# Rescheduling the routing work and the low half of the next tokens on the Vector engine in the norm steps

A Trainium2 kernel in raw Bass, reviewed for correctness before it was run.

## The reference

~~~python
import numpy as np
import jax
import jax.numpy as jnp
def _softmax(x, axis=-1):
    return jax.nn.softmax(x, axis=axis)
def _gelu(x):
    return jax.nn.gelu(x, approximate=True)
def _silu(x):
    return jax.nn.silu(x)
def _sigmoid(x):
    return jax.nn.sigmoid(x)
def _layernorm(x, axis=-1, eps=1e-05):
    m = jnp.mean(x, axis=axis, keepdims=True)
    v = jnp.var(x, axis=axis, keepdims=True)
    return (x - m) / jnp.sqrt(v + eps)
def _scatter_add(tgt, idx, src, axis=0):
    return tgt.at[idx].add(src)
def _segment_sum(src, seg, n):
    return jax.ops.segment_sum(src, seg, n)
kernel_name = 'mk_prb_d1_jaxref_r4_bec8d0'
def setup_inputs(seed: int=0):
    np.random.seed(seed)
    _w = jnp.asarray
    def _L0_attn_setup():
        import jax, jax.numpy as jnp
        from jax import lax
        import numpy as np
        DIM = 256
        H = 8
        DK = 128
        DV = 64
        GATE_NORM = 16.0
        def _gla(x, Wq, Wk, Wv, Wo, Wg, bg, Wog):
            B, S, D = x.shape
            q = (x @ Wq).reshape(B, S, H, DK)
            k = (x @ Wk).reshape(B, S, H, DK) * DK ** (-0.5)
            v = (x @ Wv).reshape(B, S, H, DV)
            alpha = jax.nn.sigmoid((x @ Wg + bg) / GATE_NORM)
            def step(state, inp):
                qt, kt, vt, at = inp
                state = at[..., None, None] * state + kt[..., None] * vt[:, :, None, :]
                out_t = jnp.einsum('bhk,bhkv->bhv', qt, state)
                return (state, out_t)
            state0 = jnp.zeros((B, H, DK, DV), x.dtype)
            xs = (jnp.moveaxis(q, 1, 0), jnp.moveaxis(k, 1, 0), jnp.moveaxis(v, 1, 0), jnp.moveaxis(alpha, 1, 0))
            _, outs = lax.scan(step, state0, xs)
            out = jnp.moveaxis(outs, 0, 1).reshape(B, S, H * DV)
            og = jax.nn.sigmoid(x @ Wog)
            return out * og @ Wo
        key = jax.random.key(seed)
        ks = jax.random.split(key, 8)
        B, S = (2, 1024)
        def xavier(k, shape, gain=1.0):
            fan_in, fan_out = (shape[0], shape[1])
            lim = gain * np.sqrt(6.0 / (fan_in + fan_out))
            return jax.random.uniform(k, shape, jnp.float32, -lim, lim)
        g = 2 ** (-2.5)
        return {'x': jax.random.normal(ks[0], (B, S, DIM), jnp.float32), 'Wq': xavier(ks[1], (DIM, H * DK), g), 'Wk': xavier(ks[2], (DIM, H * DK), g), 'Wv': xavier(ks[3], (DIM, H * DV), g), 'Wo': xavier(ks[4], (H * DV, DIM)), 'Wg': xavier(ks[5], (DIM, H)), 'bg': jnp.zeros((H,), jnp.float32), 'Wog': xavier(ks[6], (DIM, H * DV))}
    _L0_attn_in = _L0_attn_setup()
    def _L0_ffn_setup():
        import jax, jax.numpy as jnp
        import numpy as np
        B, S, H, I = (2, 512, 256, 128)
        E, K, G, TG = (64, 8, 8, 4)
        SCALE = 2.5
        CAP = 256
        key = jax.random.key(seed)
        ks = jax.random.split(key, 6)
        hidden_states = jax.random.normal(ks[0], (B, S, H), jnp.float32)
        gate_w = jax.random.normal(ks[1], (E, H), jnp.float32) * 0.02
        gate_bias = jax.random.normal(ks[2], (E,), jnp.float32) * 0.02
        w_gate = jax.random.normal(ks[3], (E, H, I), jnp.float32) * (1.0 / np.sqrt(H))
        w_up = jax.random.normal(ks[4], (E, H, I), jnp.float32) * (1.0 / np.sqrt(H))
        w_down = jax.random.normal(ks[5], (E, I, H), jnp.float32) * (1.0 / np.sqrt(I))
        return {'hidden_states': hidden_states, 'gate_w': gate_w, 'gate_bias': gate_bias, 'w_gate': w_gate, 'w_up': w_up, 'w_down': w_down}
    _L0_ffn_in = _L0_ffn_setup()
    _d = {'L0_attn_x': _L0_attn_in['x'], 'L0_attn_Wq': _L0_attn_in['Wq'], 'L0_attn_Wk': _L0_attn_in['Wk'], 'L0_attn_Wv': _L0_attn_in['Wv'], 'L0_attn_Wo': _L0_attn_in['Wo'], 'L0_attn_Wg': _L0_attn_in['Wg'], 'L0_attn_bg': _L0_attn_in['bg'], 'L0_attn_Wog': _L0_attn_in['Wog'], 'L0_ffn_gate_w': _L0_ffn_in['gate_w'], 'L0_ffn_gate_bias': _L0_ffn_in['gate_bias'], 'L0_ffn_w_gate': _L0_ffn_in['w_gate'], 'L0_ffn_w_up': _L0_ffn_in['w_up'], 'L0_ffn_w_down': _L0_ffn_in['w_down']}
    _x0 = _d['L0_attn_x']
    _d['L0_attn_x'] = jax.random.normal(jax.random.fold_in(jax.random.key(seed), 1), (4, 2048, 256), dtype=_x0.dtype)
    del _x0
    return _d
def reference(L0_attn_x, L0_attn_Wq, L0_attn_Wk, L0_attn_Wv, L0_attn_Wo, L0_attn_Wg, L0_attn_bg, L0_attn_Wog, L0_ffn_gate_w, L0_ffn_gate_bias, L0_ffn_w_gate, L0_ffn_w_up, L0_ffn_w_down):
    def _L0_attn_ref(x, Wq, Wk, Wv, Wo, Wg, bg, Wog):
        import jax, jax.numpy as jnp
        from jax import lax
        import numpy as np
        DIM = 256
        H = 8
        DK = 128
        DV = 64
        GATE_NORM = 16.0
        def _gla(x, Wq, Wk, Wv, Wo, Wg, bg, Wog):
            B, S, D = x.shape
            q = (x @ Wq).reshape(B, S, H, DK)
            k = (x @ Wk).reshape(B, S, H, DK) * DK ** (-0.5)
            v = (x @ Wv).reshape(B, S, H, DV)
            alpha = jax.nn.sigmoid((x @ Wg + bg) / GATE_NORM)
            def step(state, inp):
                qt, kt, vt, at = inp
                state = at[..., None, None] * state + kt[..., None] * vt[:, :, None, :]
                out_t = jnp.einsum('bhk,bhkv->bhv', qt, state)
                return (state, out_t)
            state0 = jnp.zeros((B, H, DK, DV), x.dtype)
            xs = (jnp.moveaxis(q, 1, 0), jnp.moveaxis(k, 1, 0), jnp.moveaxis(v, 1, 0), jnp.moveaxis(alpha, 1, 0))
            _, outs = lax.scan(step, state0, xs)
            out = jnp.moveaxis(outs, 0, 1).reshape(B, S, H * DV)
            og = jax.nn.sigmoid(x @ Wog)
            return out * og @ Wo
        return _gla(x, Wq, Wk, Wv, Wo, Wg, bg, Wog)
    def _L0_ffn_ref(hidden_states, gate_w, gate_bias, w_gate, w_up, w_down):
        import jax, jax.numpy as jnp
        import numpy as np
        B, S, H, I = (2, 512, 256, 128)
        E, K, G, TG = (64, 8, 8, 4)
        SCALE = 2.5
        CAP = 256
        b, s, h = hidden_states.shape
        x = hidden_states.reshape(-1, h)
        n = x.shape[0]
        logits = x.astype(jnp.float32) @ gate_w.astype(jnp.float32).T
        scores = jax.nn.sigmoid(logits)
        sfc = scores + gate_bias[None, :]
        group_scores = jax.lax.top_k(sfc.reshape(n, G, E // G), 2)[0].sum(-1)
        gidx = jax.lax.top_k(group_scores, TG)[1]
        gmask = jnp.zeros((n, G), bool).at[jnp.arange(n)[:, None], gidx].set(True)
        smask = jnp.repeat(gmask, E // G, axis=1)
        tmp = jnp.where(smask, sfc, -jnp.inf)
        topk_idx = jax.lax.top_k(tmp, K)[1]
        topk_w = jnp.take_along_axis(scores, topk_idx, axis=1)
        topk_w = topk_w / (topk_w.sum(-1, keepdims=True) + 1e-20)
        topk_w = topk_w * SCALE
        e = topk_idx.reshape(-1)
        token = jnp.repeat(jnp.arange(n), K)
        oh = jax.nn.one_hot(e, E, dtype=jnp.int32)
        pos = jnp.take_along_axis(jnp.cumsum(oh, 0) - 1, e[:, None], 1)[:, 0]
        valid = pos < CAP
        pos_c = jnp.where(valid, pos, CAP)
        buf = jnp.zeros((E, CAP + 1, h), x.dtype).at[e, pos_c].set(x[token])[:, :CAP]
        g = jnp.einsum('ech,ehi->eci', buf, w_gate)
        u = jnp.einsum('ech,ehi->eci', buf, w_up)
        y = jnp.einsum('eci,eih->ech', jax.nn.silu(g) * u, w_down)
        y_slots = y[e, jnp.minimum(pos, CAP - 1)]
        w_slot = topk_w.reshape(-1) * valid.astype(topk_w.dtype)
        out = jnp.zeros((n, h), jnp.float32).at[token].add(y_slots * w_slot[:, None])
        return out.reshape(b, s, h)
    x = L0_attn_x
    xn = _layernorm(x, axis=-1)
    x = x + _L0_attn_ref(xn, L0_attn_Wq, L0_attn_Wk, L0_attn_Wv, L0_attn_Wo, L0_attn_Wg, L0_attn_bg, L0_attn_Wog) + _L0_ffn_ref(xn, L0_ffn_gate_w, L0_ffn_gate_bias, L0_ffn_w_gate, L0_ffn_w_up, L0_ffn_w_down)
    return x
_drawn_inputs = setup_inputs
def setup_inputs(seed=0):
    import zlib
    import numpy as np
    out = dict(_drawn_inputs(seed))
    spreads = {'L0_attn_bg': (0.0, 0.8)}
    factors = {'L0_attn_Wq': 8.0,
     'L0_attn_Wk': 8.0,
     'L0_attn_Wv': 8.0,
     'L0_attn_Wo': 8.0,
     'L0_attn_Wg': 8.0,
     'L0_attn_Wog': 8.0}
    for name, (base, spread) in spreads.items():
        noise = np.random.default_rng([zlib.crc32(name.encode()), seed]).standard_normal(out[name].shape)
        drawn = base * np.exp(spread * noise) if base else spread * noise
        out[name] = jnp.asarray(drawn.astype(out[name].dtype))
    for name, factor in factors.items():
        out[name] = (out[name] * factor).astype(out[name].dtype)
    return out
~~~

## The kernel before

This version passed the check below.

Parts that the change does not touch are left out, as marked.

~~~python
from contextlib import ExitStack
import concourse.bass as bass
from concourse import mybir
F32 = mybir.dt.float32
BF16 = mybir.dt.bfloat16
F32R = mybir.dt.float32r
PARTS = ((0, 0), (0, 1), (1, 0))
U32 = mybir.dt.uint32
ALU = mybir.AluOpType
ACT = mybir.ActivationFunctionType
AX = mybir.AxisListType
P = 128
B, S, D = 4, 2048, 256
H, DK, DV = 8, 128, 64
HV = H * DV
KD = D // P
KO = HV // P
N = B * S
C = S // P
T = N // P
BP = B * P
PAIRS = H // 2
E, I, G, TG, K = 64, 128, 8, 4, 8
EG = E // G
CAP = 256
NHALF = CAP // P
SCALE_OUT = 2.5
GATE_NORM = 16.0
NR = E + H
XW = D + E
ROWS = N + CAP
BIG = 3.0e38
TAKEN = 3.3e38
STEP_E = H
STEP_N = 3
S_COUNT = (C - 1) // STEP_N
S_SLOTS = S_COUNT + 1
E0 = S_SLOTS + 1
E1 = E0 + E // STEP_E
DIRECT = E0 - 1
N_CONSTS = 5
HT = P // 2
TH = 2 * T
EB = 4
CB = 8
COUNT_AT = [(s, 2) for s in range(2, H + 1)] + [(H, 3)]
assert len(COUNT_AT) == E // CB
FOUR_AT = [(s, place) for s in range(1, H) for place in ((0, 4, 2) if s == 4 else (0, 2))] + [(H, 0)]
FOUR_AT.sort(key=lambda at: (at[0], (0, 1, 2, 4, 3).index(at[1])))
assert len(FOUR_AT) == E // EB
NORM_CHAIN = 3
ROUTE_LINKS = (7, 4, 3, 5)
ROUTE_CHAIN = sum(ROUTE_LINKS)
ROUTED_AT = ((1, 3), (4, 3), (H, 0))
ACROSS_AT = ((2, 1), (5, 1), (H, 3))
SCAN_LAG = 4
PE_WARM = 18
def at(c, per, k):
    return c * per + k
def build(nc, x_in, Wq, Wk, Wv, Wo, Wg, bg, Wog, gate_w, gate_bias, w_gate, w_up, w_down, out):
    with ExitStack() as ctx:
        def sb(name, shape, dt=F32):
            return ctx.enter_context(nc.sbuf_tensor(name, shape, dt))
        def sem(name):
            return ctx.enter_context(nc.semaphore(name))
        xT_dram = nc.dram_tensor("xT_dram", (C, P, KD * BP), F32).ap()
        table = nc.dram_tensor("table", (ROWS, XW), F32).ap()
        decay_dram = nc.dram_tensor("decay_dram", (C, 2, H * B, P), F32).ap()
        acc = nc.dram_tensor("acc", (ROWS, D), F32).ap()
        bank = [ctx.enter_context(nc.psum_tensor(f"bank{i}", [P, 512], F32)) for i in range(8)]
# ... lines 71 to 96 left out
        V = sb("V", [P, B, HV])
# ... lines 98 to 104 left out
        ARENA = 5120
# ... lines 106 to 243 left out
        def wait_apart(eng, semaphore, value):
# ... lines 245 to 247 left out
            eng.wait_ge(semaphore, value)
        def is_first(c):
            return isinstance(c, int) and c == 0
        def in_turns(kind):
            return kind in ("slots", "experts", "last")
        def tokens_bank(c, k):
            return bank[6] if is_first(c) and k == 1 else bank[7]
        def og_slots(kind):
            return (1, 3, 5, 8) if in_turns(kind) else (1, 3, 5, 7)
        turns = [("v", 0), ("q", 0), ("v", 1), ("k", 0), ("v", 2), ("v", 3)]
        for h in range(1, H + 1):
            turns += [("q", h)] if h < H else []
            turns += [("og", og_slots("experts").index(h))] if h in og_slots("experts") else []
            turns += [("k", h)] if h < H else []
        def bank_of(kind, what, i):
            if in_turns(kind):
                return bank[turns.index((what, i)) % 2]
            return bank[{"q": 0, "k": 1, "v": 4, "og": 4}[what]]
        def bank_free(eng, c, kind, what, i):
# ... lines 267 to 273 left out
            elif before == "og":
                eng.wait_ge(og_cp, 4 * c + k + 1)
            else:
                eng.wait_ge(qk_cp, at(c, 16, 2 * k + (before == "k") + 1))
        expert_bank = (bank[7], bank[4])
        def is_last(c):
            return isinstance(c, int) and c == C - 1
        def wait_past(eng, semaphore, value):
            if not isinstance(value, int) or value > 0:
                eng.wait_ge(semaphore, value)
        block = ctx.enter_context(nc.Block())
        @block.sync
        def _(sp):
# ... lines 287 to 291 left out
            def norm_io(c, more=False):
                sp.wait_ge(xn_ready, c + 1)
                if is_first(c):
                    sp.wait_ge(xn_dve, 1)
                sp.dma_start(tab_tiles[c][:, :, 0:D], xn).then_inc(xn_stored, 16)
                if is_first(c):
                    sp.wait_ge(xT_dve, 2)
                sp.wait_ge(xT_cp, 2 * (c + 1))
# ... lines 300 to 324 left out
            def load_addend(c, src):
                if not isinstance(c, int) or c > 1:
                    wait_apart(sp, wo_cp, 4 * (c - 1))
                if not isinstance(c, int) or 1 < c <= E0:
                    wait_apart(sp, res_out, 16 * (c - 1))
                sp.dma_start(addend[:, :, :], src).then_inc(add_in, 16)
# ... lines 331 to 337 left out
            def step(c, kind, more=True):
                first = isinstance(c, int) and c == 0
                ends = 8 if not isinstance(c, int) else 6
                load_decay(c, 3)
                if not first:
                    load_carry(c, 1)
                if kind == "norm":
                    norm_io(STEP_N * c + 1, more=True)
                if kind in ("norm", "lists") and not first:
                    store_res(c, acc_tiles[c - 1])
                if kind == "experts":
# ... lines 349 to 352 left out
                load_decay(c + 1, 0)
                if kind == "norm":
                    norm_io(STEP_N * c + 2, more=True)
                if kind == "experts":
# ... lines 357 to 360 left out
                load_decay(c + 1, 1)
                if kind == "norm" or kind == "lists" and c < S_SLOTS:
                    load_addend(c + 1, x_tiles[c])
                if kind == "experts":
# ... lines 365 to 369 left out
                load_decay(c + 1, 2)
                if kind == "norm":
                    norm_io(STEP_N * c + 3, more)
                if kind == "experts":
# ... lines 374 to 378 left out
            for p in range(3):
                load_decay(0, p)
            step(0, "norm")
            for b in range(B):
                sp.dma_start(acc_batch[b][DIRECT * P:S, :], x_in[b][DIRECT * P:S, :]).then_inc(init_acc, 16)
            step(1, "norm")
            with sp.Fori(2, S_COUNT - 1) as c:
                step(c, "norm")
            step(S_COUNT - 1, "norm", more=False)
            step(S_COUNT, "lists")
            step(S_SLOTS, "lists")
# ... lines 390 to 419 left out
        def _(pool):
# ... lines 421 to 462 left out
            def step(c):
                if not is_first(c):
                    weights_out(STEP_N * c)
                for n in range(1, STEP_N + 1):
# ... lines 467 to 495 left out
            def add_attention(c, e):
                pool.wait_ge(wo_cp, 4 * c)
                if e > 0:
                    pool.wait_ge(scattered, 16 * NHALF * e)
                else:
                    pool.wait_ge(init_acc, 16 * B)
                pool.dma_start(acc_tiles[c - 1], res[:, :, :], accum_op=ALU.add).then_inc(att_added, 16)
# ... lines 503 to 534 left out
        def _(pe):
# ... lines 536 to 543 left out
            def tokens_back(c, k):
                if k == 0:
                    pe.wait_ge(xn_ready, c + 1)
                    if is_first(c):
                        pe.wait_ge(xn_dve, 1)
                    wait_past(pe, aT_cp, c)
                elif not is_first(c):
                    pe.wait_ge(xT_cp, 2 * c + 1)
                for b in range(B):
                    last = tr(tokens_bank(c, k)[:, b * P:(b + 1) * P], xn[:, b, k * P:(k + 1) * P], ident[:, :])
                last.then_inc(xT_ps, 1)
            def router(c):
                pe.wait_ge(xT_cp, 2 * (c + 1))
                if is_first(c):
                    pe.wait_ge(xT_dve, 2)
                    pe.wait_ge(gwT_cp, 1)
# ... lines 560 to 634 left out
            def proj_og(c, kind, j):
# ... lines 636 to 638 left out
                elif j > 0:
                    pe.wait_ge(og_cp, 4 * c + j)
                else:
                    if is_first(c):
                        pe.wait_ge(w_split, 4)
                    pe.wait_ge(v_cp, 4 * c + 4)
# ... lines 645 to 665 left out
            def outputs(c, p):
                pe.wait_ge(a_cp, at(c, 8, 2 * p + 2))
                pe.wait_ge(v_cp, 4 * c + 4)
                if p > 0:
                    pe.wait_ge(gate_done, at(c, 4, p))
                elif not is_first(c):
                    pe.wait_ge(wo_cp, 4 * c if not is_last(c) else 4 * (C - 2))
                if not is_first(c):
                    pe.wait_ge(qs_ready, at(c - 1, 4, p + 1))
                    pe.wait_ge(state_up, at(c - 1, 4, p + 1))
                for b in range(B):
                    for u in range(2):
                        h = 2 * p + u
                        last = mm(bank[5][u * DV:(u + 1) * DV, b * P:(b + 1) * P], V[:, b, h * DV:(h + 1) * DV],
                                  At[:, u, b, :], start=True, stop=is_first(c))
                    for u in range(2 if not is_first(c) else 0):
                        last = mm(bank[5][u * DV:(u + 1) * DV, b * P:(b + 1) * P], state[:, 2 * p + u, b, :],
                                  carry[:, p % 2, u, b, :], start=False, stop=True)
# ... lines 684 to 720 left out
            def expert_tokens(c, j):
                e = (c - E0) * STEP_E + j
                pe.wait_ge(gathered[j % 2], ((c - E0) * (STEP_E // 2) + j // 2 + 1) * 16 * NHALF)
                if not isinstance(e, int) or e > 1:
                    pe.wait_ge(y_cp, e - 1)
                for k in range(KD):
# ... lines 727 to 741 left out
            def expert_down(c, j):
# ... lines 743 to 747 left out
                last.then_inc(y_ps, 1)
            def beside(c, kind, s, place):
                if kind == "norm":
                    n = STEP_N * c + 1 + s // 3
                    if s % 3 == 1 and place in (1, 2):
# ... lines 753 to 769 left out
            def step(c, kind):
# ... lines 771 to 778 left out
                proj_qk(c, kind, 0, 0)
                beside(c, kind, 0, 1)
                proj_v(c, kind, 1)
                if first:
# ... lines 783 to 797 left out
                for s in range(1, H + 1):
                    if s > 1 and not is_last(c):
                        keys_back(c, s - 1)
                    if s > 1 and not is_last(c):
                        scores(c, s - 1)
                    beside(c, kind, s, 0)
                    if s < H:
                        proj_qk(c, kind, s, 0)
# ... lines 806 to 811 left out
                    if s == H and is_last(c):
                        scores(c, s - 1)
                        out_part(0, (0, 1))
                        out_part(1, (0, 1))
                    beside(c, kind, s, 1)
                    if s < H:
                        proj_qk(c, kind, s, 1)
                    beside(c, kind, s, 2)
                    if s % 2 == 0:
                        outputs(c, s // 2 - 1)
                    beside(c, kind, s, 4)
                    if not is_last(c):
                        update(c, s - 1)
                    beside(c, kind, s, 3)
            step(0, "norm")
            pe.wait_ge(w_split, 5)
            with pe.Fori(1, S_COUNT) as c:
                step(c, "norm")
            step(S_COUNT, "count")
            step(S_SLOTS, "slots")
# ... lines 832 to 842 left out
        def _(act):
# ... lines 844 to 847 left out
            def normalise(c):
                act.wait_ge(rstd_ready, c + 1)
                wait_past(act, xn_stored, 16 * c)
                wait_past(act, xT_ps, 2 * c)
                for b in range(B // 2 if is_first(c) else B):
                    ins = f(xn[:, b, :], xt[:, b, :], ACT.Identity, scale=rstd[:, b:b + 1], bias=shift[:, b:b + 1])
                ins.then_inc(xn_ready, 1)
# ... lines 855 to 866 left out
            def tokens(c, k):
                if is_first(c):
                    act.wait_ge(xT_dve, k + 1)
                    f(xp[:, 0, k, :], xnT[:, k, :], ACT.Copy).then_inc(xT_cp, 1)
# ... lines 871 to 928 left out
            def expert_gate(c, j):
                e = (c - E0) * STEP_E + j
                act.wait_ge(gu_ps, e + 1)
                f(sg, expert_bank[j % 2][:, 0:CAP], ACT.Sigmoid).then_inc(sg_ready, 1)
            def beside(c, kind, s, place):
                if kind == "norm":
                    n = STEP_N * c + 1 + s // 3
                    if s % 3 == 0 and place == 1:
# ... lines 937 to 957 left out
            def step(c, kind):
# ... lines 959 to 961 left out
                if first:
                    weights_high("og")
                else:
                    beside(c, kind, 0, 1)
                v_copy(c, kind, 1)
                qk_copy(c, kind, 0, 1)
# ... lines 968 to 972 left out
                if first:
                    beside(c, kind, 0, 1)
                    v_copy(c, kind, 3)
                    normalise(1)
                if kind in ("norm", "count", "slots"):
                    keys_weighted(c, 0)
                if not first:
                    v_copy(c, kind, 3)
                if kind == "norm" and not first:
                    normalise(STEP_N * c + 1)
                for s in range(1, H + 1):
                    if s > 1 and kind in ("norm", "count", "slots"):
                        keys_weighted(c, s - 1)
                    beside(c, kind, s, 0)
                    if s < H:
                        qk_copy(c, kind, s, 0)
                    if s in og_slots(kind) and in_turns(kind):
                        og_gate(c, kind, og_slots(kind).index(s))
                    if s == H and kind != "last":
                        tokens_high(c + 1)
                    beside(c, kind, s, 1)
                    if s < H:
                        qk_copy(c, kind, s, 1)
                    if kind == "norm" and s % 3 == 0:
                        normalise(STEP_N * c + 1 + s // 3)
                    if s in og_slots(kind) and kind == "count":
                        og_gate(c, kind, og_slots(kind).index(s))
                    beside(c, kind, s, 2)
                    if s % 2 == 0:
                        outs_high(c, s // 2 - 1)
            step(0, "norm")
            with act.Fori(1, S_COUNT) as c:
                step(c, "norm")
            step(S_COUNT, "count")
            step(S_SLOTS, "slots")
# ... lines 1008 to 1012 left out
        def _(dve):
            tt, ts = dve.tensor_tensor, dve.tensor_scalar
            def chained(semaphore, base):
                n = [0]
                def link(ins, apart=False):
                    n[0] += 1
                    ins.then_inc(semaphore, 1)
                    if apart:
                        wait_apart(dve, semaphore, base + n[0])
                    else:
                        dve.wait_ge(semaphore, base + n[0])
                return link, n
# ... lines 1025 to 1054 left out
            def route_groups(c):
# ... lines 1056 to 1071 left out
                assert n[0] == ROUTE_LINKS[0]
            def route_ranks(c):
                link, n = chained(route_chain, c * ROUTE_CHAIN + sum(ROUTE_LINKS[:1]))
                left_out = rank.rearrange("p (b g) -> p b g", b=B)
# ... lines 1076 to 1083 left out
                assert n[0] == ROUTE_LINKS[1]
            def route_top(c):
                link, n = chained(route_chain, c * ROUTE_CHAIN + sum(ROUTE_LINKS[:2]))
                masked_g = masked.rearrange("p b e -> p (b e)").rearrange("p (a g) -> p a g", g=EG)
# ... lines 1088 to 1096 left out
                assert n[0] == ROUTE_LINKS[2]
            def route_weights(c):
                link, n = chained(route_chain, c * ROUTE_CHAIN + sum(ROUTE_LINKS[:3]))
                wait_past(dve, sel_kept, c)
# ... lines 1101 to 1108 left out
                assert n[0] == ROUTE_LINKS[3]
            def tokens_low(c):
                if is_first(c):
                    dve.wait_ge(xT_cp, 2)
                    dve.wait_ge(xT_dve, 2)
                else:
                    dve.wait_ge(x_high, c)
                tt(xp[:, 1], xnT if is_first(c) else xs[:, :, :], xp[:, 0], ALU.subtract).then_inc(x_split, 1)
            statistics(0)
            def weights_low(name):
                w = split_of[name][0]
                dve.wait_ge(w_high, list(split_of).index(name) + 1)
                tt(w[:, 1], raw[name], w[:, 0], ALU.subtract).then_inc(w_split, 1)
            def tokens_kept(k):
                dve.wait_ge(xT_ps, k + 1)
                dve.tensor_copy(xnT[:, k, :], tokens_bank(0, k)[:, :]).then_inc(xT_dve, 1)
            scales(0)
            dve.wait_ge(rstd_ready, 1)
            for b in range(B // 2, B):
                ins = ts(xn[:, b, :], xt[:, b, :], rstd[:, b:b + 1], shift[:, b:b + 1], ALU.mult, ALU.add)
            ins.then_inc(xn_dve, 1)
            tokens_kept(0)
            tokens_kept(1)
            tokens_low(0)
            weights_low("v")
            dve.wait_ge(w_const, 64)
            weights_low("q")
            gates(0)
            decays_products(0)
            weights_low("k")
            route_groups(0)
            statistics(1)
            weights_low("og")
            scales(1)
            tab_link, _ = chained(tab_chain, 0)
            def keep_group(g):
                dve.wait_ge(cnt_ps, g + 1)
                if g == 0:
                    for left_arena in (xn_stored, xT_stored, wt_stored, dec_stored):
                        dve.wait_ge(left_arena, 16 * C)
                dve.tensor_copy(rise[:, g * CB:(g + 1) * CB, :].rearrange("p e t -> p (e t)"), bank[7][:, :])\
                   .then_inc(cnt_cp, 1)
            def keep_totals():
                dve.wait_ge(cnt_cp, E // CB)
                dve.tensor_copy(totals, rise[:, :, HT - 1]).then_inc(cnt_cp, 1)
            def keep_firsts():
                dve.wait_ge(first_ps, 1)
                tab_link(dve.memset(rise[:, :, HT - 1:HT], 1.0))
                dve.tensor_copy(sums[:, :], bank[7][:, E:2 * E])
                tab_link(dve.tensor_copy(firsts, bank[7][:, 0:E]))
                dve.nop().then_inc(first_cp, 1)
                dve.wait_ge(slot_row_ready, 1)
                for g in range(2):
                    reach_half(g)
            def reach_half(g):
                for j in range(EB // 2):
                    ins = ts(reach[:, g % 2, j, :], slot_row, firsts[:, EB * g + j:EB * g + j + 1], None, ALU.is_ge)
                ins.then_inc(reach_dve, 1)
            def count_four(q):
                wait_past(dve, tok_sum, q - 1)
                dve.wait_ge(tok_ps, q + 1)
                four = expert_bank[q % 2][:, :].rearrange("p (e h t) -> p e h t", e=EB, h=NHALF)
                slots = slot_col[:, None, :, None].broadcast_to([P, EB, NHALF, HT - 1])
                tt(passed[:, q % 2, :, :, 0:HT - 1], four[:, :, :, 0:HT - 1], slots, ALU.is_le).then_inc(tok_passed, 1)
                dve.tensor_copy(tiles[:, EB * q:EB * (q + 1), :], four[:, :, :, HT - 1]).then_inc(tok_cnt, 1)
                dve.wait_ge(tok_passed, q + 1)
                dve.tensor_reduce(cnt[:, EB * q:EB * (q + 1), :], passed[:, q % 2, :, :, 0:HT - 1], AX.X, ALU.add)\
                    .then_inc(tok_sum, 1)
                if q + 2 < E // EB:
                    reach_half(q + 2)
            def make_lists():
                dve.wait_ge(tok_cnt, E // EB)
                dve.wait_ge(tok_sum, E // EB)
                trash = trash_col[:, None, :].broadcast_to([P, E, NHALF])
                slots = slot_col[:, None, :].broadcast_to([P, E, NHALF])
                tab_link(dve.scalar_tensor_tensor(cnt, tiles, float(HT), cnt, ALU.mult,
                                                  ALU.add))
                tab_link(dve.scalar_tensor_tensor(cnt, cnt, -float(HT), trash, ALU.add,
                                                  ALU.subtract))
                tab_link(tt(tiles, sums[:, :, None].broadcast_to([P, E, NHALF]), slots, ALU.is_gt))
                tab_link(tt(cnt, cnt, tiles, ALU.mult))
                dve.tensor_copy(idx_all[:, E:E + 2, :], trash[:, 0:2, :])
                tt(idx_all[:, 0:E, :], cnt, trash, ALU.add).then_inc(idx_ready, 1)
            def decay_scan(c, h):
                dve.wait_ge(dec_in[(h // 2) % 2], 16 * (at(c, 2, h // 4) + 1))
                if not (isinstance(c, int) and c == 0):
                    dve.wait_ge(kw_cp, at(c - 1, 8, h + 1))
                dve.tensor_tensor_scan(Dt[:, h, :, :].rearrange("p b t -> p (b t)"),
                                       decay[:, (h // 2) % 2, (h % 2) * BP:(h % 2 + 1) * BP],
                                       eye_b[:, :, :].rearrange("p b t -> p (b t)"), 0.0, ALU.mult,
                                       ALU.add).then_inc(scan_done, 1)
            def scan_ahead(c, s):
                h = (s - 1 - SCAN_LAG) % H
                if h < H - SCAN_LAG and is_last(c):
                    return
                decay_scan(c if h >= H - SCAN_LAG else c + 1, h)
            def keys_weighted(c, h):
                dve.wait_ge(scan_done, at(c, 8, h + 1))
                dve.wait_ge(kt_ps, at(c, 8, h + 1))
                tt(kw[:, :, :], bank[3][:, :].rearrange("p (b d) -> p b d", b=B),
                   Dt[:, h, :, P - 1:P].broadcast_to([P, B, DK]), ALU.mult).then_inc(kw_cp, 1)
            def scores_decayed(c, h):
                dve.wait_ge(scan_done, at(c, 8, h + 1))
                dve.wait_ge(s_ps, at(c, 8, h + 1))
                tt(At[:, h % 2, :, :], bank[2][:, :].rearrange("p (b t) -> p b t", b=B), Dt[:, h, :, :], ALU.mult)\
                    .then_inc(a_cp, 1)
            def ends_kept(c, p):
                dve.wait_ge(carry_in[p % 2], 16 * (at(c - 1, 2, p // 2) + 1))
                dve.tensor_copy(last[:, p % 2], carry[:, p % 2, :, :, P - 1]).then_inc(ends_cp, 1)
            def queries_scaled(c, p):
                dve.wait_ge(ends_cp, at(c - 1, 4, p) + 1)
                dve.wait_ge(qk_cp, at(c, 16, 4 * p + 3))
                both = carry[:, p % 2].rearrange("p u b t -> p u (b t)")
                tt(both, both, qT[:, :, :], ALU.mult).then_inc(qs_ready, 1)
            def pair_gated(c, p):
                dve.wait_ge(oi_ps, at(c, 4, p) + 1)
                dve.wait_ge(og_cp, at(c, 4, p) + 1)
                if is_first(c) and p == 0:
                    dve.wait_ge(zero_rows, 16 * 2 * NHALF)
                else:
                    dve.wait_ge(g_low, at(c, 4, p))
                tt(gated[:, :], bank[5][:, :], og[:, p, :], ALU.mult).then_inc(gate_done, 1)
            def pair_state(c, p):
                both = state[:, 2 * p:2 * p + 2].rearrange("p u b v -> p (u b) v")
                added = bank[6][:, :].rearrange("p (r v) -> p r v", v=DV)
                if is_first(c):
                    dve.wait_ge(u_ps, at(c, 4, p) + 1)
                    dve.tensor_copy(both, added).then_inc(state_up, 1)
                    return
                dve.wait_ge(oi_ps, at(c, 4, p) + 1)
                dve.wait_ge(ends_cp, at(c - 1, 4, p) + 1)
                kept = last[:, p % 2].rearrange("p u b -> p (u b)")[:, :, None].broadcast_to([P, 2 * B, DV])
                tt(both, both, kept, ALU.mult).then_inc(state_scaled, 1)
                dve.wait_ge(state_scaled, at(c - 1, 4, p) + 1)
                dve.wait_ge(u_ps, at(c, 4, p) + 1)
                tt(both, both, added, ALU.add).then_inc(state_up, 1)
            def outs_low(c, p):
                dve.wait_ge(g_high, at(c, 4, p) + 1)
                tt(gT[:, 1, p, :], gated[:, :], gT[:, 0, p, :], ALU.subtract).then_inc(g_low, 1)
            def projected(c, b, kind):
                dve.wait_ge(wo_ps, 4 * (c - 1) + (b + 1 if kind != "last" else B))
                source = out_bank(c, b)
                if kind == "experts":
                    if b == 0 and isinstance(c, int):
                        dve.wait_ge(res_out, 16 * DIRECT)
                    elif b == 0:
                        dve.wait_ge(att_added, 16 * (c - E0))
                    dve.tensor_copy(res[:, b, :], source).then_inc(wo_cp, 1)
                    return
                if kind == "end":
                    if b == 0:
                        dve.wait_ge(add_in, 16 * (DIRECT + 2))
                    tt(res_end[:, b, :], source, addend_end[:, b, :], ALU.add).then_inc(wo_cp, 1)
                    return
                dve.wait_ge(add_in, 16 * (c if kind != "last" else DIRECT + 2))
                tt(res[:, b, :], source, addend[:, b, :], ALU.add).then_inc(wo_cp, 1)
            def expert_hidden(c, j):
                e = (c - E0) * STEP_E + j
                dve.wait_ge(sg_ready, e + 1)
                tt(hT, expert_bank[j % 2][:, 0:CAP], sg, ALU.mult).then_inc(hs_ready, 1)
                dve.wait_ge(hs_ready, e + 1)
                tt(hT, hT, expert_bank[j % 2][:, CAP:2 * CAP], ALU.mult).then_inc(h_ready, 1)
            def weights_low_e(c, j):
                dve.wait_ge(wgu_high, (c - E0) * STEP_E + j + 1)
                tt(wgu_p[:, 1], wgu[:, j % 2], wgu_p[:, 0], ALU.subtract).then_inc(wgu_split, 1)
            def tokens_low_e(c, j):
                e = (c - E0) * STEP_E + j
                dve.wait_ge(xg_high, e + 1)
                tt(xgT[:, 1, :], expert_bank[j % 2][:, :], xgT[:, 0, :], ALU.subtract).then_inc(xg_cp, 1)
            def expert_out(c, j):
                e = (c - E0) * STEP_E + j
                dve.wait_ge(y_ps, e + 1)
                dve.wait_ge(share_kept, e + 1)
                dve.wait_ge(yb_free, e + 1)
                for half in range(NHALF):
                    ins = ts(yb[:, j % 2, half, :], expert_bank[j % 2][:, half * D:(half + 1) * D],
                             share[:, j % 2, half:half + 1], None, ALU.mult)
                ins.then_inc(y_cp, 1)
            def beside(c, kind, s, place):
                if kind == "norm":
                    n = STEP_N * c + 1 + s // 3
                    if s == 0 and place == 3:
                        if not is_first(c):
                            route_groups(n - 1)
                            scales(n)
                    if s in (3, 6) and place == 1:
                        scales(n)
                    if (s, place) in ((0, 4), (3, 3), (6, 3)):
                        route_ranks(n - 1)
                        route_top(n - 1)
                    if s % 3 == 1 and place == 1:
                        route_weights(n - 1)
                    if (s, place) in ((1, 3), (4, 3), (H, 1)):
                        gates(n)
                    if s in (2, 5) and place == 0:
                        route_groups(n)
                    if (s, place) in ((2, 1), (5, 1), (H, 3)):
                        decays_products(n)
                    if s in (2, H) and place == 3 and not (isinstance(n, int) and n == C - 1):
                        statistics(n + 1)
                if kind == "count" and s == 0 and place == 3:
                    route_groups(C - 1)
                    route_ranks(C - 1)
                if kind == "count" and s == 0 and place == 4:
                    route_top(C - 1)
                    route_weights(C - 1)
                if kind == "count" and s > 0:
                    for pe_place in {2: (1, 2), 3: (3,)}.get(place, ()):
                        if (s, pe_place) in COUNT_AT:
                            keep_group(COUNT_AT.index((s, pe_place)))
                    if place == 3 and s == H:
                        keep_totals()
                if kind == "slots" and s == 0 and place == 3:
                    keep_firsts()
                if kind == "slots" and (s, place) in FOUR_AT:
                    count_four(FOUR_AT.index((s, place)))
                if kind == "slots" and s == H and place == 3:
                    make_lists()
                if kind == "experts" and s > 0:
                    if place == 0:
                        if s > 1:
                            tokens_low_e(c, s - 1)
                            expert_out(c, s - 2)
                    if place == 2:
                        expert_hidden(c, s - 1)
                        if s < H:
                            weights_low_e(c, s)
            def step(c, kind):
                beside(c, kind, 0, 0)
                beside(c, kind, 0, 1)
                if kind != "experts":
                    beside(c, kind, 0, 3)
                if not is_first(c) and not is_last(c):
                    projected(c, 0, kind)
                    projected(c, 1, kind)
                beside(c, kind, 0, 4)
                for s in range(1, H + 1):
                    if kind == "experts":
                        keys_weighted(c, s - 1)
                    scores_decayed(c, s - 1)
                    if s == 1 and kind in ("experts", "last") and not (isinstance(c, int) and c == E0):
                        expert_out(c - 1, STEP_E - 1)
                    if s == 1 and kind == "experts":
                        weights_low_e(c, 0)
                    if s == 1 and not is_first(c) and not is_last(c):
                        projected(c, 2, kind)
                        if kind == "experts":
                            tokens_low_e(c, 0)
                        projected(c, 3, kind)
                    if s % 2 and not is_first(c):
                        ends_kept(c, s // 2)
                    if s == 6 and kind == "norm":
                        statistics(STEP_N * c + STEP_N)
                    early = kind in ("slots", "experts")
                    if early:
                        beside(c, kind, s, 0)
                    scan_ahead(c, s)
                    if not early:
                        beside(c, kind, s, 0)
                    beside(c, kind, s, 1)
                    if s % 2 and kind in ("experts", "last"):
                        queries_scaled(c, s // 2)
                    beside(c, kind, s, 2)
                    if s % 2 and not is_first(c) and kind not in ("experts", "last"):
                        queries_scaled(c, s // 2)
                    if s == H and kind != "last":
                        tokens_low(c + 1)
                    if s % 2 == 0:
                        pair_gated(c, s // 2 - 1)
                        if not is_last(c):
                            pair_state(c, s // 2 - 1)
                    beside(c, kind, s, 4)
                    if s == H and kind == "norm":
                        outs_low(c, s // 2 - 1)
                    beside(c, kind, s, 3)
                    if s % 2 == 0 and not (s == H and kind == "norm"):
                        outs_low(c, s // 2 - 1)
                    if is_last(c) and 4 <= s <= 7:
                        projected(c, s - 4, kind)
            decay_scan(0, 0)
            decay_scan(0, 1)
            weights_low("o")
            decay_scan(0, 2)
            decay_scan(0, 3)
            step(0, "norm")
            with dve.Fori(1, S_COUNT - 1) as c:
                step(c, "norm")
            step(S_COUNT - 1, "norm")
            step(S_COUNT, "count")
            step(S_SLOTS, "slots")
            step(E0, "experts")
            with dve.Fori(E0 + 1, E1) as c:
                step(c, "experts")
            step(C - 1, "last")
            for b in range(B):
                projected(C, b, "end")
_INS = ["L0_attn_x", "L0_attn_Wq", "L0_attn_Wk", "L0_attn_Wv", "L0_attn_Wo", "L0_attn_Wg", "L0_attn_bg",
        "L0_attn_Wog", "L0_ffn_gate_w", "L0_ffn_gate_bias", "L0_ffn_w_gate", "L0_ffn_w_up", "L0_ffn_w_down"]
_OUTS = [((4, 2048, 256), "float32")]
def kernel(**inputs):
    import numpy as _np
    import concourse.bacc as _bacc
    from concourse import mybir as _mybir
    from concourse.bass_utils import run_bass_kernel_spmd as _run
    nc = _bacc.Bacc("TRN2", target_bir_lowering=False, num_devices=1)
    arrays, args = {}, []
    for name in _INS:
        a = _np.ascontiguousarray(inputs[name])
        arrays[f"in_{name}_dram"] = a
        args.append(nc.dram_tensor(f"in_{name}_dram", a.shape, _mybir.dt.from_np(a.dtype), kind="ExternalInput").ap())
    for i, (shape, dtype) in enumerate(_OUTS):
        dt = _mybir.dt.from_np(_np.dtype(dtype))
        args.append(nc.dram_tensor(f"out_{i}_dram", shape, dt, kind="ExternalOutput").ap())
    build(nc, *args)
    r = _run(nc, [arrays], core_ids=[0])
    return r.results[0]["out_0_dram"]
~~~

## The change

The change spreads the Vector engine's routing work more evenly over the slots of a norm step. In the first step, the ranks, top-k and weights of tile 0 move behind the first scores. The second tile's ranks and top-k are split over two slots, and the third tile's weights move to a new place 5 in the last slot. In that slot the gates and `tokens_low(c + 1)` also run before the decay scan, so that the tensor engine gets the next step's token split sooner.

~~~diff
--- before.py
+++ after.py
@@ -1292,13 +1292,19 @@
                             route_groups(n - 1)
                             scales(n)
                     if s in (3, 6) and place == 1:
                         scales(n)
-                    if (s, place) in ((0, 4), (3, 3), (6, 3)):
+                    if (s, place) == ((1, 5) if is_first(c) else (0, 4)) or (s, place) == (6, 3):
                         route_ranks(n - 1)
                         route_top(n - 1)
-                    if s % 3 == 1 and place == 1:
+                    if (s, place) == (3, 3):
+                        route_ranks(n - 1)
+                    if (s, place) == (4, 0):
+                        route_top(n - 1)
+                    if (s, place) in ((1, 5) if is_first(c) else (1, 1), (4, 1)):
                         route_weights(n - 1)
+                    if (s, place) == (H, 5):
+                        route_weights(n)
                     if (s, place) in ((1, 3), (4, 3), (H, 1)):
                         gates(n)
                     if s in (2, 5) and place == 0:
                         route_groups(n)
@@ -1361,18 +1367,24 @@
                         statistics(STEP_N * c + STEP_N)
                     early = kind in ("slots", "experts")
                     if early:
                         beside(c, kind, s, 0)
+                    beside(c, kind, s, 5)
+                    late = s == H and kind == "norm"
+                    if late:
+                        beside(c, kind, s, 1)
+                        tokens_low(c + 1)
                     scan_ahead(c, s)
                     if not early:
                         beside(c, kind, s, 0)
-                    beside(c, kind, s, 1)
+                    if not late:
+                        beside(c, kind, s, 1)
                     if s % 2 and kind in ("experts", "last"):
                         queries_scaled(c, s // 2)
                     beside(c, kind, s, 2)
                     if s % 2 and not is_first(c) and kind not in ("experts", "last"):
                         queries_scaled(c, s // 2)
-                    if s == H and kind != "last":
+                    if s == H and kind not in ("norm", "last"):
                         tokens_low(c + 1)
                     if s % 2 == 0:
                         pair_gated(c, s // 2 - 1)
                         if not is_last(c):
~~~

## The check

The check is the build for the chip, then a run in the instruction-level simulator with its race detector on. The run must end, and the outputs must be finite and agree with the reference within bounds. The ways it can end:

A. it passes
B. a data race: two accesses to the same memory (SBUF, PSUM or DRAM) that nothing orders, a PSUM bank conflict among them
C. a semaphore race: a wait that different increments can meet, or an increment or clear that is not ordered with a wait and can change what the wait sees
D. deadlock or hang: instructions wait on each other for ever, whether the build finds the cycle, the simulator stops, or the run times out
E. NaN or inf turns up in an output or on the way
F. wrong values: finite, but they differ from the reference by more than the check allows
G. a read of memory that was never written or still holds another tile's data, or an access out of bounds
H. the build refuses the kernel: no space, an operand or instruction that the hardware rules do not allow, or a check of the builder such as low-precision accumulation
I. the chip stops the program with an error

## The review, before the run

**Tile indices of the routing calls (highest risk).** `beside` sets `n = STEP_N * c + 1 + s // 3`. So n is 3c+1 for s = 0..2, 3c+2 for s = 3..5 and 3c+3 for s = 6..8. The calls after the change are:
- Groups: 3c at (0,3) when not first (tile 0 is done before the steps), 3c+1 at (2,0), 3c+2 at (5,0).
- Ranks: 3c at (0,4), or (1,5) in the first step; 3c+1 at (3,3); 3c+2 at (6,3).
- Top: 3c beside its ranks; 3c+1 at (4,0); 3c+2 at (6,3).
- Weights: 3c at (1,1) or (1,5); 3c+1 at (4,1); then `if (s, place) == (H, 5): route_weights(n)`.

At s = H = 8, `8 // 3` is 2, so this n is 3c+3. The call it replaces ran at (7,1) as `route_weights(n - 1)`, which was tile 3c+2. The new call therefore skips tile 3c+2 and names tile 3c+3, whose groups, ranks and top have not run. The next step names 3c+3 again at (1,1), and the count step does so for tile 15.

**Counts on `route_chain`.** `route_weights` builds its chain from `c * ROUTE_CHAIN + sum(ROUTE_LINKS[:3])`. `ROUTE_CHAIN` is 7+4+3+5 = 19, and the first three links sum to 14. In step 0 at (8,5) the Vector engine has issued:
- tile 0: 19
- tile 1: 19
- tile 2: 7 + 4 + 3 = 14

That is 52 in all. The call is `route_weights(3)`, with base 3·19 + 14 = 71. Its first link raises the semaphore to 53, then waits for 72. The visible uses of this semaphore are the Vector engine's own chained links, and that engine is the one waiting. The correct base for tile 2 is 52, which would make the wait 53.

**`sel_kept`.** `wait_past(dve, sel_kept, c)` comes before the links and now asks for 3. Only the weights of tiles 0 and 1 exist by then. Its producer is not shown, but a count kept per tile would already stop the engine here. Either wait leaves the engine stuck in step 0, before any hardware loop starts. The other engines then stop on `x_split`, `gate_done` and `state_up`.

**Order against `gates`.** Place 5 of slot H comes before `gates(n)` at (H,1), so the weights would still precede the next tile's gates. The position is sound; only the argument is off.

**Tuple parsing.** `((1, 5) if is_first(c) else (1, 1), (4, 1))` is a two-element tuple whose first element is conditional. Safe.

**First step.** Ranks, top and weights of tile 0 run in order at (1,5), before `gates(1)` at (1,3) and `route_groups(1)` at (2,0). The chain counts are 7, 11, 14 and 19. Safe.

**Split of tile 3c+1.** Ranks at (3,3), top at (4,0), weights at (4,1), then `gates(3c+2)` at (4,3). The order and bases agree. Safe.

**Earlier `tokens_low(c + 1)`.** It waits for `x_high`. ScalarE's `tokens_high(c + 1)` runs at s == H after `keys_weighted(c, 7)`, which needs the scan of head 7, issued at s = 4. The scan now behind `tokens_low` is `decay_scan(c + 1, 3)`, which step c does not need. The write to `xp[:, 1]` is ordered by `x_high`. No cycle seen.

**Earlier `gates` at (H,1).** PE's router at (H,0) follows `scores(c, 7)`, whose bank the Vector engine has freed by `scores_decayed(c, 6)`. Safe.

**Other kinds.** Count, slots and experts have no branch for place 5, and `tokens_low` still runs once per step for every kind but last. Safe.

**Shapes, dtypes, banks.** Unchanged.

The least trusted place is `route_weights(n)` at (H,5): its waits cannot be met.

A 2%, B 1%, C 1%, D 94%, E 0.3%, F 1%, G 0.4%, H 0.2%, I 0.1%.

Forecast: D.

## The result

The version deadlocked.

~~~text
DeadlockException: Deadlock detected!
simulate(): machine quiescent with 8 timeline(s) still parked — deadlock:
  core 0 I-121: parked on SemWait { wait: SyncWait { sync_type: semaphore, id: 184, ant_name: Some("scan_done"), wait_mode: sem_ge_imm, wait_value: Some(12), wait_reg: None }, receive_overhead_ns: 0 }
  core 0 I-2463: parked on SemWait { wait: SyncWait { sync_type: semaphore, id: 131, ant_name: Some("alpha_ready"), wait_mode: sem_ge_imm, wait_value: Some(4), wait_reg: None }, receive_overhead_ns: 12 }
  core 0 I-6327: parked on SemWait { wait: SyncWait { sync_type: semaphore, id: 130, ant_name: Some("zg_ready"), wait_mode: sem_ge_imm, wait_value: Some(4), wait_reg: None }, receive_overhead_ns: 8 }
  core 0 I-6329: parked on DeviceAcquire { device: Engine { engine: Activation, component: WAIT_STAGE }, role: OTHER, parts: DeviceParts { mask: 65535, mode: 0 } }
  core 0 I-6331: parked on DeviceAcquire { device: Engine { engine: Activation, component: WAIT_STAGE }, role: OTHER, parts: DeviceParts { mask: 65535, mode: 0 } }
  core 0 I-6333: parked on DeviceAcquire { device: Engine { engine: Activation, component: WAIT_STAGE }, role: OTHER, parts: DeviceParts { mask: 65535, mode: 0 } }
  core 0 I-7707: parked on SemWait { wait: SyncWait { sync_type: semaphore, id: 137, ant_name: Some("sel_kept"), wait_mode: sem_ge_imm, wait_value: Some(3), wait_reg: None }, receive_overhead_ns: 11 }
  core 0 I-786: parked on SemWait { wait: SyncWait { sync_type: semaphore, id: 136, ant_name: Some("weight_ready"), wait_mode: sem_ge_imm, wait_value: Some(3), wait_reg: None }, receive_overhead_ns: 8 }
  Core 0: PL waits for DVE, DVE waits for PL.
  The program has branches, so an instruction said to be still to come may never run.
  Core 0: PL is stuck at I-786 (DMACopy, kernel.py:461): weight_ready (Sem136) is 2 and must be >= 3. DVE I-7718 (TensorScalarPtr, kernel.py:1107) would add 1, but comes 6 instructions after I-7707, where DVE is stuck; 7 more instructions would add to it.
  Core 0: DVE is stuck at I-7707 (EventSemaphore, just before kernel.py:1102): sel_kept (Sem137) is 2 and must be >= 3. PL I-787 (TensorCopy, kernel.py:462) would add 1, but comes 1 instruction after I-786, where PL is stuck; 7 more instructions would add to it.
  Core 0: ACT is stuck at I-6327 (Activation, kernel.py:864): zg_ready (Sem130) is 3 and must be >= 4. DVE I-7720 (TensorTensor, kernel.py:1045) would add 1, but comes 7 instructions after I-7707, where DVE is stuck; 6 more instructions would add to it.
[cut]
~~~

## The repair

A later version passed the same check. Against the failing version:

~~~diff
--- before.py
+++ after.py
@@ -1294,22 +1294,20 @@
                     if s in (3, 6) and place == 1:
                         scales(n)
                     if (s, place) == ((1, 5) if is_first(c) else (0, 4)) or (s, place) == (6, 3):
                         route_ranks(n - 1)
                         route_top(n - 1)
                     if (s, place) == (3, 3):
                         route_ranks(n - 1)
                     if (s, place) == (4, 0):
                         route_top(n - 1)
-                    if (s, place) in ((1, 5) if is_first(c) else (1, 1), (4, 1)):
+                    if (s, place) in ((1, 5) if is_first(c) else (1, 1), (4, 1), (H, 5)):
                         route_weights(n - 1)
-                    if (s, place) == (H, 5):
-                        route_weights(n)
                     if (s, place) in ((1, 3), (4, 3), (H, 1)):
                         gates(n)
                     if s in (2, 5) and place == 0:
                         route_groups(n)
                     if (s, place) in ((2, 1), (5, 1), (H, 3)):
                         decays_products(n)
                     if s in (2, H) and place == 3 and not (isinstance(n, int) and n == C - 1):
                         statistics(n + 1)
                 if kind == "count" and s == 0 and place == 3:
~~~

## Why

**The fault.** It lies in two added lines:

`if (s, place) == (H, 5):`
`route_weights(n)`

Inside `beside`, `n = STEP_N * c + 1 + s // 3`. At c = 0 and s = H = 8, `8 // 3` is 2, so n is 3.

The call these lines replace sat at (7, 1) under `s % 3 == 1 and place == 1`. There `7 // 3` is also 2, so its `route_weights(n - 1)` handled tile 2. The new call drops the `- 1` and asks for tile 3. Tile 2 is skipped, and tile 3's groups, ranks and top have not been issued.

**How the message comes about.** `route_weights` runs `wait_past(dve, sel_kept, c)` with its tile number, here 3. In step 0 the Vector engine has issued only two weight calls before this one:
- tile 0 at (1, 5)
- tile 1 at (4, 1)

These match the reported `weight_ready (Sem136) is 2` and `sel_kept (Sem137) is 2`.

In code order on the Vector engine, the wait I-7707 comes first. I-7718, which would make `weight_ready` 3, comes six instructions later. On Pool, the wait I-786 for `weight_ready` 3 comes first, and I-787, which would make `sel_kept` 3, comes next.

So the Vector engine waits for Pool to keep a third selection. Pool waits for a third set of weights from the Vector engine. Each increment stands behind a wait for the other. With tile 2 the Vector wait would have been for 2, already met.

**Two other waits agree on the place.**
- `zg_ready` is 3 and must be 4. `gates` has run for tiles 0, 1 and 2, and `gates(3)` at (H, 1) comes after place 5. That I-7720 belongs to `gates` is an inference, since its body is left out.
- A waiter needs `scan_done` 12. Four scans run before step 0, and slots 1 to 7 issue one each, which makes 11. The twelfth is `scan_ahead(c, s)` in slot 8, after place 5.

**The repair.** It adds `(H, 5)` to the tuple that leads to `route_weights(n - 1)` and deletes the separate `route_weights(n)`. Step 0 then handles tile 2 at that place. Its first wait is `sel_kept` 2, and its chain base is 2·19 + 14 = 52, the count already reached: 19 + 19 + 7 + 4 + 3.

This is a cure, because the skipped tile gets its weights again; no wait is weakened. Both halves of the edit are needed.

The repair leaves every other part of the change as it was: the `late` block, the earlier `tokens_low`, the split of ranks and top over (3, 3) and (4, 0), and the first step's (1, 5). The passing run clears these lines as far as the check goes.

**Not settled.** The `route_chain` wait inside the wrong call was never reached. By count it would raise the semaphore to 53 and wait for 72, a second block on its own; not run. What values a tile-3 call would have computed is also not shown. The listing does not name the engines behind I-121 and I-2463, and the end of the output is cut.

## On a chip

It would hang a chip too, though no chip run is shown. By the code and the tool message, each increment comes after a wait for the other on its own engine, and the Trainium skill's "Debugging Trainium Hangs" lists an unsatisfiable set of semaphore waits among the usual causes of a kernel hang.

## The review in hindsight

The forecast was right. The deciding step was to evaluate n at the new place and compare it with the removed call: "At s = H = 8, `8 // 3` is 2, so this n is 3c+3", against (7,1), "which was tile 3c+2".

Putting numbers on `sel_kept` ("now asks for 3. Only the weights of tiles 0 and 1 exist by then") gave exactly the reported 2 against 3. The review treated `route_chain` before `sel_kept`, but it also said that the `sel_kept` wait comes before the links, and that is where the engine stopped.

One side claim does not match the run: "The other engines then stop on `x_split`, `gate_done` and `state_up`." Five of the eight parked timelines show `scan_done`, `alpha_ready`, `zg_ready`, `sel_kept` and `weight_ready`, and the other three wait for the Activation engine's wait stage; none shows those three semaphores. ScalarE's stop, if I-7720 belongs to `gates`, could have been looked for at the first work behind the new call: `gates(n)` at (H, 1) comes straight after place 5. This does not touch the verdict.

## What to carry to other kernels

When a call moves to another slot of a schedule, evaluate its index expression at the old and the new slot and list which tile each call handles over one trip. Every tile should appear once per stage, in stage order.
If the index also sets a semaphore threshold, put the first trip's count beside the wait. A call that skips one tile can wait for a count that the skipped call would have brought about.
